# A change to a kernel

A Trainium2 kernel in raw Bass. Each change is traced through the code before it is run; then its result is given, and at the end why.

## The inputs

From the reference program:

~~~python
kernel_name = 'mk_adj_ffn_d2_adj_r2_ed9d74'
~~~

The reference program's inputs, by name, type and shape:

~~~text
x: float32 [16, 512, 128]
adj: float32 [16, 512, 512]
L0_gnn_W: float32 [128, 128]
L0_gnn_b: float32 [128]
L0_ffn_weight: float32 [128, 128]
L0_ffn_bias: float32 [128]
L1_gnn_w_se: float32 [3, 128]
L1_gnn_b_se: float32 [3]
L1_gnn_conv1_w: float32 [128, 128, 1]
L1_gnn_bn1_g: float32 [128]
L1_gnn_bn1_b: float32 [128]
L1_gnn_bn1_m: float32 [128]
L1_gnn_bn1_v: float32 [128]
L1_gnn_conv2_w: float32 [128, 128, 17]
L1_gnn_bn2_g: float32 [128]
L1_gnn_bn2_b: float32 [128]
L1_gnn_bn2_m: float32 [128]
L1_gnn_bn2_v: float32 [128]
L1_gnn_w_msg: float32 [128, 128]
L1_gnn_b_msg: float32 [128]
L1_gnn_w_ih: float32 [384, 256]
L1_gnn_b_ih: float32 [384]
L1_gnn_w_hh: float32 [384, 128]
L1_gnn_b_hh: float32 [384]
L1_ffn_ln_w: float32 [128]
L1_ffn_ln_b: float32 [128]
L1_ffn_W: float32 [128, 128]
L1_ffn_b: float32 [128]
~~~

## The kernel

This version passes the check below. Parts that the changes do not touch are left out, as marked.

~~~python
from contextlib import ExitStack
import concourse.bass as bass
from concourse import mybir
F32 = mybir.dt.float32
BF16 = mybir.dt.bfloat16
F32R = mybir.dt.float32r
ALU = mybir.AluOpType
ACT = mybir.ActivationFunctionType
AX_X = mybir.AxisListType.X
P = 128
B, N, C = 16, 512, 128
# ... lines 12 to 17 stand in the diff
GT = 8
GROUPS = B * NT // GT
GN = GT * P
NSE = 3
QUAD = 32
KD = 3 * QUAD + 3 * NSE
KB = 2 * QUAD + 1
# ... lines 25 to 29 left out
ACT_TILES = (1, 1, 1, 1, 1, 1, 1, 1)
DVE_TILES = (2, 2, 2, 2, 2, 2, 2, 2)
EARLY = 6
def wait(eng, sem, count):
    if not isinstance(count, int) or count > 0:
        eng.wait_ge(sem, count)
def settle(eng, passed):
# ... lines 37 to 42 stand in the diff
          w_ih, b_ih, w_hh, b_hh, ln_w, ln_b, w1, b1, out):
    with ExitStack() as ctx:
        def sb(name, shape, dt=F32):
            return ctx.enter_context(nc.sbuf_tensor(name, shape, dt))
        def sem(name):
            return ctx.enter_context(nc.semaphore(name))
# ... lines 49 to 52 left out
        ident = sb("ident", [P, P])
# ... lines 54 to 60 left out
        def sba(name, shape, dt=F32):
            return phase_a.enter_context(nc.sbuf_tensor(name, shape, dt))
        def split(name, shape):
            return sba(name + "_h", shape, F32R), sba(name + "_l", shape, F32R)
        work = sba("work", [P, 20 * N])
        def piece(first, count):
            return work[:, first * N:(first + count) * N]
        adj_in = [piece(4 * p, 4).rearrange("p (t m) -> p t m", m=N) for p in range(2)]
        adj_t = [piece(8 + 4 * p, 4).rearrange("p (t n) -> p t n", n=N) for p in range(2)]
        edge = piece(16, 4).rearrange("p (t n) -> p t n", n=N)
        conv2_nat = work[:, 12 * N:12 * N + C * TAPS].rearrange("p (i k) -> p i k", k=TAPS)
        nat = tiles(work[:, 12 * N + C * TAPS:20 * N])
        N_W0, N_WF, N_W1, N_MSG, N_IH, N_HH, N_CONV1, N_SE = 0, 1, 2, 3, 4, 10, 13, 14
        CONV2, IH, HH, CONV1 = 0, TAPS, TAPS + 6, TAPS + 9
        NSPLIT = TAPS + 10
        wt = split("wt", [P, NSPLIT, C])
# ... lines 77 to 82 stand in the diff
        part_f = tiles(gates[0:KB, 8 * P:8 * P + 3 * C])
        lnw_row, lnb_row, tmp_w = (gates[:, 8 * P + (3 + j) * C:8 * P + (4 + j) * C] for j in range(3))
        b1_cols = gates[:, 8 * P + 6 * C:8 * P + 6 * C + KB]
        emb_bias = gates[0:1, 8 * P + 7 * C:8 * P + 7 * C + NSE]
        part_bf = sba("part_bf", [KB, 3, C], BF16)
        bcol = sba("bcol", [P, 32])
        bmsg_row = sba("bmsg_row", [P, C])
        emb_vec = sba("emb_vec", [KD, 8])
# ... lines 91 to 97 stand in the diff
        deg = sba("deg", [P, NT])
        deg0 = sba("deg0", [P, 3, NT])
# ... lines 100 to 117 stand in the diff
        u_ring = [sb(f"u_ring{r}", [P, GN])[:] for r in range(2)]
        g_ring = [sb(f"g_ring{r}", [P, GN])[:] for r in range(4)]
        h_ring = [sb(f"h_ring{r}", [P, GN])[:] for r in range(4)]
        g_ring += [sb(f"g_ring{r}", [P, GN])[:] for r in range(4, GROUPS)]
        psum = ctx.enter_context(nc.psum_tensor("psum", [P, 8, N], F32))
        bank = [psum[:, i, :] for i in range(8)]
        TURN_A, TURN_B, TURN_X, TOK, CONV, CHAN, DIST_A, DIST_B = range(8)
# ... lines 125 to 128 left out
        s_wload = sem("s_wload")
# ... lines 130 to 138 left out
        s_wturn = sem("s_wturn")
        s_whigh = sem("s_whigh")
        s_wlow = sem("s_wlow")
# ... lines 142 to 145 left out
        s_in = [sem(f"s_in{p}") for p in range(2)]
# ... lines 147 to 156 left out
        s_xl = sem("s_xl")
        s_xc = sem("s_xc")
        s_q = sem("s_q")
        s_xs = sem("s_xs")
# ... lines 161 to 163 left out
        s_ffn = sem("s_ffn")
        s_x2 = sem("s_x2")
# ... lines 166 to 171 stand in the diff
        s_emb_hi = sem("s_emb_hi")
        s_emb_lo = sem("s_emb_lo")
        s_msg = sem("s_msg")
        s_msg_pre = sem("s_msg_pre")
        s_msg_tok = sem("s_msg_tok")
        s_conv2 = sem("s_conv2")
        s_conv_pre = sem("s_conv_pre")
        s_x_conv = sem("s_x_conv")
        s_x_conv_lo = sem("s_x_conv_lo")
# ... lines 181 to 184 left out
        s_nmp = sem("s_nmp")
# ... lines 186 to 195 left out
        s_n_pre = sem("s_n_pre")
        s_n = sem("s_n")
        s_x_less_n = sem("s_x_less_n")
        s_z_part = sem("s_z_part")
        s_upd = sem("s_upd")
        s_back = sem("s_back")
# ... lines 202 to 217 left out
        s_passed_pool = sem("s_passed_pool")
# ... lines 219 to 227 left out
        (G1, G2, BE1, BE2, M1, M2, V1, V2, BR, BZ, BN_, HR, HZ, HN, SC1, SC2, SH1, SH2, RZB, ZZB, HNB,
# ... lines 229 to 235 left out
        weights = [(nat[:, N_W1, :], w1), (conv2_nat, conv2_w),
                   (nat[:, N_IH:N_IH + 6, :].rearrange("p (j h) i -> p j h i", h=2),
                    w_ih.rearrange("(j o) (h i) -> o j h i", o=C, h=2)),
                   (nat[:, N_HH:N_HH + 3, :], w_hh.rearrange("(j o) i -> o j i", o=C)),
                   (nat[:, N_MSG, :], w_msg), (nat[:, N_CONV1, :], conv1_w.rearrange("o i k -> o (i k)")),
# ... lines 241 to 246 stand in the diff
                .broadcast_to([P, 4, 3, NSE])
        def parts_se(k):
# ... lines 249 to 268 left out
        def loaded(c, q):
            return (c + 2 - q) * 16
        def later(b):
            return b is not None and not (isinstance(b, int) and b == 0)
# ... lines 273 to 289 left out
        def _(sp):
            def load(b, p):
# ... lines 292 to 295 left out
                sp.dma_start(adj_in[p], adj_dram[b]).then_inc(s_in[p], 16)
                sp.dma_start(x_tok[:, graph(b), :], x_dram[b]).then_inc(s_in[p], 16)
# ... lines 298 to 301 left out
            for dst, src in weights:
                sp.dma_start(dst, src).then_inc(s_wload, 16)
            for row, v in ((lnw_row, ln_w), (lnb_row, ln_b), (bmsg_row, b_msg)):
                sp.dma_start(row[:], v.rearrange("(o c) -> o c", o=1).broadcast_to([P, C])).then_inc(s_small, 16)
# ... lines 306 to 317 left out
        def _(pool):
# ... lines 319 to 321 left out
            def vectors():
# ... lines 323 to 325 left out
                def link(ins):
                    count[0] += 1
                    ins.then_inc(s_chain, 1)
# ... lines 329 to 337 left out
                pool.tensor_scalar(bcol[:, HNB:HNB + 1], bcol[:, HN:HN + 1], 0.5, None, ALU.mult).then_inc(s_vectors, 1)
            def rstd(w, n):
                pool.wait_ge(s_stat[w], n + 1)
                settle(pool, s_passed_pool)
                pool.tensor_scalar(ln_ve[:, w, :], ln_stat[:, w, :, 2], 1.0 / C, EPS, ALU.mult, ALU.add).then_inc(s_rs[w], 1)
                pool.wait_ge(s_rs[w], 2 * n + 1)
                pool.tensor_tensor(ln_rs[:, w, :], ln_ve[:, w, :], half_neg[:, 0:NT], ALU.pow).then_inc(s_rs[w], 1)
            def edges(b, p, mt):
                pool.wait_ge(s_exp, 4 * b + mt + 1)
                pool.tensor_tensor(edge[:, mt, :], edge[:, mt, :], adj_t[p][:, mt, :], ALU.mult).then_inc(s_edge_p, 1)
            def slot(it, k):
# ... lines 349 to 358 left out
                pool.tensor_tensor(tiles(h_ring[j % 4])[:, 0:t, :], tiles(g_ring[j])[:, 0:t, :],
                                   spread(f_rs[:, j % 4, 0:t], t, C), ALU.mult).then_inc(f_norm, 1)
# ... lines 361 to 373 stand in the diff
                    rstd(1, c)
                if b is None and c is not None:
                    vectors()
                if l1:
# ... lines 378 to 380 left out
                if later(b):
# ... lines 382 to 384 left out
                if l1:
# ... lines 386 to 388 left out
                if l1:
                    pool.wait_ge(s_x_conv, 2 * b + 2)
                    wait(pool, s_z_ps, b)
                    pool.tensor_tensor(x_conv[1][:], conv_pre[:], x_conv[0][:].bitcast(F32), ALU.subtract).then_inc(s_x_conv_lo, 1)
                if d is not None:
# ... lines 394 to 399 left out
                    pool.tensor_tensor(dinv[:], deg0[:, 2, :], deg0[:, 0, :], ALU.mult).then_inc(s_dinv, 1)
# ... lines 401 to 403 left out
        def _(pe):
# ... lines 405 to 409 left out
            def spread_vectors():
                pe.wait_ge(s_folded1, 1)
                pe.matmul(bank[TURN_A][0:KB, 0:C], b1_cols, ident[:], start=True, stop=True)
                for j in range(8):
                    m = pe.matmul(bank[TURN_A][0:KD, 2 * (C + j):2 * (C + j) + 1],
                                  emb_row[:, j, :, :].rearrange("o q i -> o (q i)")[:, 0:KD],
                                  ident[0:1, 0:1], start=True, stop=True)
                m.then_inc(s_rows, 1)
            def turn_weights(first, last):
                for f in range(first, last):
                    wait(pe, s_wlow, f - 3)
                    for i in range(4 if f < FILLS - 1 else 3):
                        k = 4 * f + i
                        rows = P
                        if f == FILLS - 1:
                            src = nat[:, (N_W1, N_MSG, N_W0)[i], :]
                        elif k < TAPS:
                            src = conv2_nat[:, :, k]
                        elif k < NSPLIT:
                            src = nat[:, k - TAPS + N_IH, :]
                        else:
# ... lines 431 to 436 stand in the diff
                pe.matmul(dst, lhs[0], rhs[0], start=start, stop=False)
                pe.matmul(dst, lhs[0], rhs[1], start=False, stop=False)
                return pe.matmul(dst, lhs[1], rhs[0], start=False, stop=stop)
            def cut(parts, first, count):
                return parts[0][:, first:first + count], parts[1][:, first:first + count]
            def turn(k, n):
                pe.wait_ge(s_norm[k], n + 1)
                for t in range(NT):
                    m = pe.transpose(bank[TURN_X][:, P * t:P * t + P], xh[:, t, :], ident[:])
                m.then_inc(s_turn[k], 1)
            def tokens(dst, lhs, weight, done):
                for t in range(NT):
                    m = pe.matmul(dst[:, C * t:C * t + C], lhs[:, P * t:P * t + P], w_full[:, weight, :], start=True, stop=True)
                m.then_inc(done, 1)
            def aggregate(q, first, last):
                for mt in range(first, last):
                    m = pe.matmul(bank[TURN_B], xs[:, mt, :], adj_t[q][:, mt, :], start=(mt == 0), stop=(mt == NT - 1))
                return m
            def adj_turn(d, p, mt):
                if mt >= 2:
                    pe.wait_ge(s_adjt_even if mt == 2 else s_adjt_odd, 2 * d + 1)
                bk = bank[TURN_A if mt % 2 == 0 else TURN_B]
                for t in range(NT):
                    m = pe.transpose(bk[:, P * t:P * t + P], adj_in[p][:, t, P * mt:P * mt + P], ident[:])
                m.then_inc(s_adj_turned, 1)
            def step(b, p, c, d):
# ... lines 463 to 476 stand in the diff
                    if not l1:
                        return
                    if mt == 0:
                        pe.wait_ge(s_emb_lo, b + 1)
                        wait(pe, s_r, b)
                    if mt == 1:
                        wait(pe, s_z, b)
                    if mt >= 2:
                        pe.wait_ge(s_exp, 4 * b + mt - 1)
                    pe.matmul(bank[DIST_A + mt % 2], emb_m[:, P * mt:P * mt + P], emb_n[:],
                              start=True, stop=True).then_inc(s_dist, 1)
                if l1:
                    if isinstance(b, int) and b == 0:
# ... lines 490 to 493 left out
                    product(bank[CHAN], w(CONV1), cut(xc_s, 0, N)).then_inc(s_conv1, 1)
                    pe.wait_ge(s_xc, b + 1)
                    pe.wait_ge(s_x2, b + 1)
                    tokens(bank[TOK], xc[p], MSG, s_msg)
                if l0:
                    pe.wait_ge(s_xs, c + 1)
                    pe.wait_ge(s_adjt_even, 2 * c + 2)
                    pe.wait_ge(s_adjt_odd, 2 * c + 2)
                    if b is not None:
# ... lines 503 to 514 stand in the diff
                    pe.wait_ge(s_xt[0], c + 1)
                    if l1:
                        pe.wait_ge(s_msg_pre, b + 1)
                    tokens(bank[TOK], xh_t, W0, s_agg)
# ... lines 519 to 542 stand in the diff
                    tokens(bank[TOK], xh_t, WF, s_ffn)
# ... lines 544 to 557 stand in the diff
                        if mt % 2 == 0:
                            pe.wait_ge(s_edge_p, 2 * b + mt // 2 + 1)
                        else:
                            pe.wait_ge(s_edge_v, 2 * b + mt // 2 + 1)
# ... lines 562 to 569 stand in the diff
                    product(bank[DIST_A], w(HH), x_in, stop=False)
                    product(bank[DIST_B], w(HH + 1), x_in, stop=False)
                    if d is not None:
                        pe.wait_ge(s_adjt_odd, 2 * d + 2)
                    elif not l0:
                        pe.wait_ge(s_gh_n, b)
                    product(bank[TURN_B], w(HH + 2), x_in).then_inc(s_ghn_ps, 1)
                    x_c, x_n = cut(x_conv, 0, N), cut(x_nmp, 0, N)
                    pe.wait_ge(s_x_conv, 2 * b + 1)
                    pe.wait_ge(s_x_conv_lo, b + 1)
                    product(bank[DIST_A], w(IH), x_c, start=False, stop=False)
# ... lines 581 to 586 stand in the diff
                    product(bank[DIST_A], w(IH + 1), x_n, start=False).then_inc(s_r_ps, 1)
                    if d is not None:
                        pe.wait_ge(s_adjt_even, 2 * d + 2)
                    else:
                        pe.wait_ge(s_n_pre, b)
                    product(bank[TURN_A], w(IH + 4), x_c, stop=False)
                    product(bank[TURN_A], w(IH + 5), x_n, start=False).then_inc(s_gin_ps, 1)
                if l1:
                    product(bank[DIST_B], w(IH + 3), x_n, start=False).then_inc(s_z_ps, 1)
            steps(pe, step)
            def slot(it, k):
                if not (isinstance(it, int) and it == 0):
                    s = (it - 1) * GROUPS + k
                    pe.wait_ge(f_state, s + 1)
                    if isinstance(it, int) and it == ITERS:
# ... lines 602 to 618 left out
                if before is not None:
# ... lines 620 to 625 left out
                    for t in range(GT):
                        rows = P if t < GT - DVE_TILES[j] else P - 1
# ... lines 628 to 633 left out
        def _(act):
            act.wait_ge(s_wturn0, 1)
            act.activation(w_full[:, W0:W0 + 2, :], tiles(bank[CONV])[:, 0:2, :], ACT.Copy).then_inc(s_wfull, 1)
            def vec(c):
                return bcol[:, c:c + 1]
            def weights_high(first, last):
                for f in range(first, last):
                    act.wait_ge(s_wturn, f + 1)
                    n = min(4, NSPLIT - 4 * f)
                    ins = act.activation(wt[0][:, 4 * f:4 * f + n, :], tiles(bank[CONV + f % 4])[:, 0:n, :], ACT.Copy)
                    if f == FILLS - 2:
                        ins = act.activation(parts_se(0), embedding(), ACT.Copy)
                    ins.then_inc(s_whigh, 1)
                if last < FILLS - 1:
                    return
                act.wait_ge(s_wturn, FILLS)
                act.activation(w1_t[:], bank[CONV + (FILLS - 1) % 4][:, 0:C], ACT.Copy)
# ... lines 651 to 656 stand in the diff
                wait(act, s_edge_v, 2 * (c - 1))
                act.activation(adj_t[q][:, mt, :], bank[TURN_A], ACT.Copy).then_inc(s_adjt_even, 1)
            def exp(b, mt):
                act.wait_ge(s_dist, 4 * b + mt + 1)
                wait(act, s_nmp, b)
                act.activation(edge[:, mt, :], bank[DIST_A + mt % 2], ACT.Exp).then_inc(s_exp, 1)
            def slot(it, k):
# ... lines 664 to 668 left out
                if not (isinstance(it, int) and it == ITERS):
                    if isinstance(it, int) and it == 0:
# ... lines 671 to 678 left out
                if before is not None and ACT_TILES[before[1]]:
# ... lines 680 to 682 left out
                    first = GT - ACT_TILES[j] - DVE_TILES[j]
                    for t in range(first, first + ACT_TILES[j]):
                        ins = act.activation(tiles(h_ring[j % 4])[:, t, :], tiles(g_ring[j])[:, t, :], ACT.Copy,
                                             scale=f_rs[:, j % 4, t:t + 1])
                    ins.then_inc(f_norm_act, 1)
                before = earlier(it, k, LAG_T)
                if before is not None:
                    _, j, s = before
                    act.wait_ge(f_turn, s + 1)
                    act.activation(y_all[:, GT * j:GT * j + GT, :].rearrange("p t c -> p (t c)"),
                                   g_ps[j % 2].rearrange("p h n -> p (h n)"), ACT.Copy).then_inc(f_state, 1)
            def step(b, p, c, d):
                q = 1 - p
                l1 = exists(b)
                l0 = c is not None
# ... lines 698 to 705 stand in the diff
                        for k in range(2):
                            j = 4 * m + 2 * k
                            ins = act.activation(emb_f[m][k][:], bank[CHAN][0:KD, :], ACT.Identity,
                                                 bias=emb_vec[:, j + 1:j + 2], scale=emb_vec[:, j:j + 1])
                        ins.then_inc(s_emb_sg, 1)
                if later(b):
                    act.wait_ge(s_n_pre, b)
                    wait(act, s_upd, b - 1)
                    act.activation(n_act[:], n_pre, ACT.Tanh, bias=vec(BN_)).then_inc(s_n, 1)
                if l0:
                    act.wait_ge(s_q, c + 1)
                    wait(act, s_ffn, c)
                    act.activation(xh_t[:], bank[TURN_B], ACT.Copy).then_inc(s_xt[0], 1)
# ... lines 719 to 721 left out
                if l1:
                    wait(act, s_dist, 4 * b)
# ... lines 724 to 729 stand in the diff
                    if b is None:
                        weights_high(0, 4)
                    act.wait_ge(s_turn[1], c + 1)
                    act.wait_ge(s_agg, c + 1)
                    act.activation(xh_t[:], bank[TURN_X], ACT.Copy, bias=1.0).then_inc(s_xt[1], 1)
                    if b is None:
                        weights_high(4, FILLS - 1)
                if l1:
# ... lines 738 to 744 left out
                if l1:
                    act.wait_ge(s_conv_pre, b + 1)
                    wait(act, s_z_ps, b)
                    act.activation(x_conv[0][:], conv_pre[:], ACT.Relu, bias=vec(SH2)).then_inc(s_x_conv, 1)
                    act.wait_ge(s_x_conv, 2 * b + 1)
                    act.activation(conv_pre[:], conv_pre[:], ACT.Relu, bias=vec(SH2)).then_inc(s_x_conv, 1)
                if ends(b, B - 1):
                    slot(0, 2)
                if l1:
                    act.wait_ge(s_nmp, b + 1)
                    act.activation(x_nmp[0][:], bank[CHAN], ACT.Copy).then_inc(s_x_nmp, 1)
                if d is not None:
                    adjt_even(d, p, 2)
                if l1:
                    act.wait_ge(s_ghn_ps, b + 1)
                    wait(act, s_rh, b)
                    act.activation(gh_n, bank[TURN_B], ACT.Identity, bias=vec(HNB), scale=0.5).then_inc(s_gh_n, 1)
                if ends(b, B - 1):
                    slot(0, 3)
                if l0:
                    act.wait_ge(s_turn[2], c + 1)
                    if later(b):
# ... lines 767 to 772 stand in the diff
                if l1:
                    act.wait_ge(s_z_ps, b + 1)
                    wait(act, s_z_part, b)
                    act.activation(gate_z, bank[DIST_B], ACT.Tanh, bias=vec(ZZB), scale=0.5).then_inc(s_z, 1)
# ... lines 777 to 779 left out
        def _(dve):
            count = [0]
            def link(ins):
                count[0] += 1
                ins.then_inc(s_fold, 1)
                dve.wait_ge(s_fold, count[0])
            def vec(c):
                return bcol[:, c:c + 1]
            dve.memset(half_neg[:], -0.5)
            dve.memset(f_stat[:], C * EPS)
            dve.memset(ident[:], 1.0).then_inc(s_const, 1)
            dve.memset(ones_bf[:], 1.0)
            dve.memset(bias1[:], 0.0)
# ... lines 793 to 799 stand in the diff
            link(ins)
            dve.wait_ge(s_first, 16 * 4)
            first = nat[:, N_W0:N_W0 + 2, :]
            link(dve.tensor_reduce(bcol[:, T0:T0 + 2], first, AX_X, ALU.add))
            link(dve.tensor_tensor(bcol[:, U0:U0 + 2], bcol[:, B0:B0 + 2], bcol[:, T0:T0 + 2], ALU.subtract))
            link(dve.tensor_scalar(bcol[:, T0:T0 + 2], bcol[:, U0:U0 + 2], 1.0 / C, None, ALU.mult))
            dve.tensor_tensor(first, first, spread(bcol[:, T0:T0 + 2], 2, C), ALU.add).then_inc(s_folded0, 1)
            def fold():
                w1_nat = nat[:, N_W1, :]
                dve.wait_ge(s_small, 16 * NSMALL)
                dve.wait_ge(s_wload, 16 * NWEIGHTS)
                link(dve.tensor_tensor(tmp_w, w1_nat, lnb_row, ALU.mult))
                dve.tensor_tensor(w1_nat, w1_nat, lnw_row, ALU.mult)
                link(dve.tensor_reduce(vec(FB1), tmp_w, AX_X, ALU.add))
                link(dve.tensor_reduce(vec(B0), w1_nat, AX_X, ALU.add))
                dve.tensor_tensor(vec(FB1), vec(FB1), vec(B1), ALU.add)
                link(dve.tensor_scalar(vec(BF), vec(B0), -1.0 / C, None, ALU.mult))
                link(dve.tensor_scalar(w1_nat, w1_nat, vec(BF), float(C) ** 0.5, ALU.add, ALU.mult))
                dve.wait_ge(s_wturn0, 1)
                link(dve.tensor_scalar(nat[:, N_W0, :], w1_nat, w1_nat[:, C - 1:C], None, ALU.subtract))
                dve.tensor_copy(nat[:, N_W0, C - 1:C], vec(FB1))
                for r in range(3):
                    dve.tensor_copy(b1_cols[:, 32 * r:32 * r + 1], vec(FB1))
                for j, t, scale in EMB_BIAS:
                    ins = dve.tensor_scalar(emb_row[:, j, :, NSE * t:NSE * t + NSE],
                                            emb_bias.rearrange("o (q i) -> o q i", q=1).broadcast_to([1, 4, NSE]),
                                            scale, None, ALU.mult)
                ins.then_inc(s_folded1, 1)
            def weights_low(first, last):
                for f in range(first, last):
                    dve.wait_ge(s_whigh, f + 1)
                    n = min(4, NSPLIT - 4 * f)
                    ins = dve.tensor_tensor(wt[1][:, 4 * f:4 * f + n, :], tiles(bank[CONV + f % 4])[:, 0:n, :],
                                            wt[0][:, 4 * f:4 * f + n, :].bitcast(F32), ALU.subtract)
# ... lines 834 to 849 stand in the diff
                link(dve.tensor_tensor(part_f[:, 2, :], part_f[:, 1, :], part_bf[:, 1, :], ALU.subtract))
                link(dve.tensor_copy(part_bf[:, 2, :], part_f[:, 2, :]))
                for t in range(NT):
                    for r in range(3):
                        dve.tensor_copy(bias1[32 * r:32 * r + 1, t, :], part_bf[32 * r:32 * r + 1, r, :])
            def x_graph(b):
                return x_tok[:, graph(b), :]
            def stats(w, n):
                settle(dve, s_passed_dve)
                for t in range(0, NT, 2):
                    ins = dve.bn_stats(ln_stat[:, w, t:t + 2, :].rearrange("p t v -> p (t v)"),
                                       x_tok[:, bass.ds(n * NT + t, 2), :].rearrange("p t c -> p c t"))
                ins.then_inc(s_stat[w], 1)
            def degree(d, p):
                dve.wait_ge(s_in[p], loaded(d, p))
                wait(dve, s_dinv, 2 * d)
                dve.tensor_reduce(deg[:], adj_in[p], AX_X, ALU.add).then_inc(s_deg, 1)
                dve.wait_ge(s_deg, 3 * d + 1)
                dve.tensor_scalar(deg0[:, 0, :], deg[:], 0.0, None, ALU.not_equal).then_inc(s_deg, 1)
                dve.scalar_tensor_tensor(out=deg0[:, 1, :], in0=deg[:], scalar=0.0, in1=deg[:],
                                         op0=ALU.is_equal, op1=ALU.add).then_inc(s_deg, 1)
            def norm(w, n):
                dve.wait_ge(s_rs[w], 2 * n + 2)
                if w == 0:
# ... lines 874 to 879 stand in the diff
                    dst = xh[:, t:t + 1, :] if w < 3 else y_all[:, bass.ds(n * NT + t, 1), :]
                    ins = dve.tensor_scalar(dst, x_tok[:, bass.ds(n * NT + t, 1), :], ln_stat[:, w, t, 1:2],
                                            ln_rs[:, w, t:t + 1], ALU.subtract, ALU.mult)
                ins.then_inc(s_norm[w], 1)
            def adjt_odd(c, q, mt):
                dve.wait_ge(s_adj_turned, 4 * c + mt + 1)
                wait(dve, s_edge_p, 2 * (c - 1))
                dve.tensor_copy(adj_t[q][:, mt, :], bank[TURN_B]).then_inc(s_adjt_odd, 1)
            def edges(b, p, mt):
                dve.wait_ge(s_exp, 4 * b + mt + 1)
                dve.tensor_tensor(edge[:, mt, :], edge[:, mt, :], adj_t[p][:, mt, :], ALU.mult).then_inc(s_edge_v, 1)
            def slot(it, k):
                before = earlier(it, k, LAG_A)
                if before is not None:
# ... lines 894 to 896 left out
                    for t in range(GT - DVE_TILES[j], GT):
                        ins = dve.tensor_scalar(tiles(h_ring[j % 4])[:, t, :], tiles(g_ring[j])[:, t, :],
                                                f_stat[:, j % 4, 0, t, 1:2], f_rs[:, j % 4, t:t + 1],
                                                ALU.subtract, ALU.mult)
                    ins.then_inc(f_norm_dve, 1)
                before = earlier(it, k, LAG_S)
                if before is not None:
# ... lines 904 to 907 left out
                    for q in range(GT // 2):
                        both = g_ring[j][:, 2 * C * q:2 * C * q + 2 * C].rearrange("p (o c) -> p c o", o=2)
                        ins = dve.bn_stats(f_stat[:, j % 4, 0, 2 * q:2 * q + 2, :].rearrange("p t w -> p (t w)"), both)
                    ins.then_inc(f_bn, 1)
                group = slice(GT * k, GT * k + GT)
                if isinstance(it, int) and it == ITERS:
                    dve.wait_ge(f_mm, (ITERS - 1) * GROUPS + k + 1)
                    dve.tensor_tensor(y_all[:, group, :], x_tok[:, group, :],
                                      y_ps[k % 2].rearrange("p h (t c) -> p (h t) c", c=C), ALU.add).then_inc(f_out, 1)
                else:
# ... lines 918 to 924 left out
                    dve.scalar_tensor_tensor(out=u_ring[k % 2], in0=t_ring[k % 2], scalar=STEP, in1=src,
                                             op0=ALU.mult, op1=ALU.add).then_inc(f_u, 1)
                before = earlier(it, k, LAG_V)
                if before is not None:
# ... lines 929 to 932 left out
                    dve.tensor_reduce(f_var[:, j % 2, :], squares, AX_X, ALU.add).then_inc(f_v, 1)
            def step(b, p, c, d):
                q = 1 - p
                l1 = exists(b)
                l0 = c is not None
                if l0:
# ... lines 939 to 941 left out
                    dve.scalar_tensor_tensor(out=xs[:], in0=xh[:], scalar=1.0, in1=spread(dinv[:], NT, C),
                                             op0=ALU.add, op1=ALU.mult).then_inc(s_xs, 1)
# ... lines 944 to 947 left out
                if d is not None and (b is not None or not l0):
                    degree(d, p)
# ... lines 950 to 963 stand in the diff
                    dve.wait_ge(s_r, b)
                    dve.wait_ge(s_gh_n, b)
                    wait(dve, s_n, b - 1)
                    dve.scalar_tensor_tensor(out=n_pre, in0=gate_r, scalar=1.0, in1=gh_n,
                                             op0=ALU.add, op1=ALU.mult).then_inc(s_rh, 1)
                    dve.wait_ge(s_rh, b)
# ... lines 970 to 983 stand in the diff
                        ins = dve.memset(g_ps[r][3 * QUAD:P, 1, C * (NT - DVE_TILES[r]):], 1.0)
# ... lines 985 to 995 stand in the diff
                    dve.wait_ge(s_agg_scaled, c + 1)
                    dve.scalar_tensor_tensor(out=x_graph(c), in0=agg_tok[:], scalar=0.0, in1=x_graph(c),
# ... lines 998 to 1003 stand in the diff
                if l0:
                    norm(1, c)
# ... lines 1006 to 1008 left out
                if l1:
                    edges(b, p, 1)
                if later(b):
# ... lines 1012 to 1015 left out
                if l1:
                    edges(b, p, 3)
                if later(b):
# ... lines 1019 to 1022 left out
                if l0:
                    dve.wait_ge(s_ffn, c + 1)
                    dve.tensor_tensor(x_graph(c), x_graph(c), tiles(bank[TOK]), ALU.add).then_inc(s_x2, 1)
                    dve.wait_ge(s_x2, c + 1)
# ... lines 1027 to 1035 stand in the diff
                    adjt_odd(d, p, 1)
                if l0 and b is None:
# ... lines 1038 to 1042 left out
                if l0 and b is not None:
# ... lines 1044 to 1046 left out
                if l1:
                    dve.wait_ge(s_x_nmp, b + 1)
                    wait(dve, s_z_ps, b)
                    dve.tensor_tensor(x_nmp[1][:], bank[CHAN], x_nmp[0][:].bitcast(F32), ALU.subtract).then_inc(s_x_nmp_lo, 1)
                if ends(b, B - 1):
                    slot(0, 3)
                if l0:
                    dve.wait_ge(s_xt[2], c + 1)
                    dve.tensor_tensor(xc_s[1][:], xc[q][:], xc_s[0][:].bitcast(F32), ALU.subtract).then_inc(s_xl, 1)
# ... lines 1056 to 1061 stand in the diff
_INS = ['x', 'adj', 'L0_gnn_W', 'L0_gnn_b', 'L0_ffn_weight', 'L0_ffn_bias', 'L1_gnn_w_se', 'L1_gnn_b_se',
        'L1_gnn_conv1_w', 'L1_gnn_bn1_g', 'L1_gnn_bn1_b', 'L1_gnn_bn1_m', 'L1_gnn_bn1_v', 'L1_gnn_conv2_w',
# ... lines 1064 to 1086 left out
~~~

## The check

Each version is built for the chip and then run in the instruction-level simulator with its race detector on. The run must end, and the outputs must be finite and agree with the reference within bounds. A version can fail by a data race, a semaphore race, a deadlock, NaN or inf, wrong values, a read of memory that it has not written, or a refusal by the build. The simulator fills memory that was never written with NaN and refuses most reads of bytes that still belong to an earlier tile.

## Change 1, to the kernel above

~~~diff
--- before.py
+++ after.py
@@ -12,6 +12,9 @@
 NT = N // P
 TAPS = 17
 HALO = TAPS // 2
+PHASE = N // 2 + HALO
+EDGE = HALO // 2 - 1
+INNER = N // 2 + 1
 EPS = 1e-5
 ITERS = 30
 STEP = 0.01
@@ -37,6 +40,8 @@
     eng.sem_inc(passed, 1)
 def tiles(ap):
     return ap.rearrange("p (t c) -> p t c", c=C)
+def phases(ap):
+    return ap.rearrange("p (m s) -> p s m", s=2)
 def spread(col, n, width):
     return col.rearrange("p (t o) -> p t o", o=1).broadcast_to([P, n, width])
 def build(nc, x, adj, w0, b0, wf, bf, w_se, b_se, conv1_w, bn1, conv2_w, bn2, w_msg, b_msg,
@@ -77,6 +82,7 @@
         W0, WF, MSG = range(3)
         w_full = sba("w_full", [P, 3, C])
         wse = split("wse", [P, 4, QUAD])
+        wsum = split("wsum", [P, HALO, C])
         gates = sba("gates", [P, 4 * N])
         gate_r, gate_z, gh_n, n_pre = (gates[:, N * j:N * j + N] for j in range(4))
         emb_row = gates[0:1, 0:8 * P].rearrange("o (j q i) -> o j q i", j=8, q=4)
@@ -91,7 +97,9 @@
         ln_stat = sba("ln_stat", [P, 4, NT, 3])
         ln_ve = sba("ln_ve", [P, 4, NT])
         ln_rs = sba("ln_rs", [P, 4, NT])
-        xh = sba("xh", [P, NT, C])
+        xh_mem = sba("xh_mem", [P, 2 * PHASE])
+        xh = tiles(xh_mem[:, 0:N])
+        diff = xh_mem[:].rearrange("p (s j) -> p s j", s=2)
         xh_t = sba("xh_t", [P, N])
         xc = [sba(f"xc{p}", [P, N]) for p in range(2)]
         xc_s = split("xc_s", [P, N])
@@ -100,18 +108,17 @@
         dinv = sba("dinv", [P, NT])
         xs = sba("xs", [P, NT, C])
         agg_tok = sba("agg_tok", [P, NT, C])
-        h_full = sba("h_full", [P, N])
-        h_pad = split("h_pad", [P, N + 2 * HALO])
+        h_full = sba("h_full", [P, N + 2 * HALO])
+        h_odd = split("h_odd", [P, PHASE])
+        diff_s = split("diff_s", [P, 2, PHASE])
         emb_m = sba("emb_m", [KD, N], F32R)
         emb_n = sba("emb_n", [KD, N], F32R)
         emb_f = [[sba(f"emb_f{w}{k}", [KD, N]) for k in range(2)] for w in range(2)]
-        msg_pre = sba("msg_pre", [P, NT, C])
         msg_tok = sba("msg_tok", [P, NT, C])
         conv_pre = sba("conv_pre", [P, N])
         x_conv = split("x_conv", [P, N])
         x_nmp = split("x_nmp", [P, N])
         n_act = sba("n_act", [P, N])
-        x_less_n = sba("x_less_n", [P, N])
         upd = sba("upd", [P, N])
         phase_a.close()
         t_ring = [sb(f"t_ring{r}", [P, GN])[:] for r in range(2)]
@@ -166,6 +173,12 @@
         s_conv1 = sem("s_conv1")
         s_h1 = sem("s_h1")
         s_h1_lo = sem("s_h1_lo")
+        s_sums = sem("s_sums")
+        s_diff = sem("s_diff")
+        s_diff_hi = sem("s_diff_hi")
+        s_diff_lo = sem("s_diff_lo")
+        s_common = sem("s_common")
+        s_common_read = sem("s_common_read")
         s_emb = sem("s_emb")
         s_emb_sg = sem("s_emb_sg")
         s_emb_v = sem("s_emb_v")
@@ -241,6 +254,8 @@
                    (nat[0:NSE, N_SE, :], w_se)]
         NWEIGHTS = len(weights)
         FILLS = 8
+        SUM_FILLS = 2
+        sum_nat = [tiles(conv_pre[:]), tiles(n_act[:])]
         def embedding():
             at = 3 * C
             return bank[CONV + (FILLS - 2) % 4][:, at:at + NSE].rearrange("p (q t i) -> p q t i", q=1, t=1) \
@@ -361,13 +376,26 @@
             def step(b, p, c, d):
                 l1 = exists(b)
                 if l1:
+                    pool.wait_ge(s_h1, 2 * b + 1)
+                    if c is not None:
+                        pool.wait_ge(s_xs, c + 1)
+                    inner = slice(EDGE, EDGE + INNER)
+                    odd = phases(h_full[:])[:, 1, inner]
+                    for k in range(2):
+                        even = phases(h_full[:, 2 * k:2 * k + 2 * (EDGE + INNER)])[:, 0, inner]
+                        ins = pool.tensor_tensor(diff[:, k, inner], even, odd, ALU.subtract)
+                    ins.then_inc(s_diff, 1)
+                    pool.wait_ge(s_diff_hi, b + 1)
+                    pool.tensor_tensor(diff_s[1][:, :, inner], diff[:, :, inner], diff_s[0][:, :, inner].bitcast(F32),
+                                       ALU.subtract).then_inc(s_diff_lo, 1)
                     for w in range(2):
                         pool.wait_ge(s_emb_sg, 2 * b + w + 1)
                         pool.tensor_tensor(emb_f[w][0][:], emb_f[w][0][:], emb_f[w][1][:], ALU.mult).then_inc(s_emb_v, 1)
-                    pool.wait_ge(s_msg_pre, b + 1)
-                    wait(pool, s_nmp, b)
-                    settle(pool, s_passed_pool)
-                    pool.tensor_scalar(msg_tok[:], msg_pre[:], 0.0, None, ALU.max).then_inc(s_msg_tok, 1)
+                if b is None and c is not None:
+                    pool.wait_ge(s_wload, 16 * NWEIGHTS)
+                    for k in range(SUM_FILLS):
+                        even, odd = (conv2_nat[:, :, 8 * k + h:8 * k + h + 7:2].rearrange("p i t -> p t i") for h in range(2))
+                        pool.tensor_tensor(sum_nat[k], even, odd, ALU.add).then_inc(s_sums, 1)
                 if b is None:
                     rstd(0, d)
                 if c is not None:
@@ -431,6 +459,14 @@
                             src, rows = nat[0:NSE, N_SE, :], NSE
                         m = pe.transpose(bank[CONV + f % 4][:, C * i:C * i + rows], src, ident[0:rows, 0:rows])
                     m.then_inc(s_wturn, 1)
+            def turn_sums():
+                for k in range(SUM_FILLS):
+                    f = FILLS + k
+                    pe.wait_ge(s_sums, k + 1)
+                    pe.wait_ge(s_wlow, f - 3)
+                    for i in range(4):
+                        m = pe.transpose(bank[CONV + f % 4][:, C * i:C * i + C], sum_nat[k][:, i, :], ident[:])
+                    m.then_inc(s_wturn, 1)
             def w(j):
                 return wt[0][:, j, :], wt[1][:, j, :]
             def product(dst, lhs, rhs, start=True, stop=True):
@@ -463,14 +499,32 @@
                 q = 1 - p
                 l1 = exists(b)
                 l0 = c is not None
+                def turn_adjacency(first, last):
+                    if first == 0:
+                        pe.wait_ge(s_in[p], loaded(d, p))
+                        if later(b):
+                            pe.wait_ge(s_n_pre, b)
+                    for mt in range(first, last):
+                        adj_turn(d, p, mt)
+                def common():
+                    if isinstance(b, int) and b == 0:
+                        pe.wait_ge(s_wlow, FILLS - 1 + SUM_FILLS)
+                    pe.wait_ge(s_h1_lo, b + 1)
+                    for i in range(HALO + 1):
+                        weight = (wsum[0][:, i, :], wsum[1][:, i, :]) if i < HALO else w(CONV2 + TAPS - 1)
+                        m = product(bank[TURN_X][:, 0:N // 2], weight, cut(h_odd, i, N // 2), start=(i == 0), stop=(i == HALO))
+                    m.then_inc(s_common, 1)
                 def conv2(first, last):
                     if not l1:
                         return
                     if first == 0:
-                        pe.wait_ge(s_h1_lo, b + 1)
+                        pe.wait_ge(s_diff_lo, b + 1)
                         wait(pe, s_conv_pre, b)
                     for k in range(first, last):
-                        m = product(bank[CONV], w(CONV2 + k), cut(h_pad, k, N), start=(k == 0), stop=(k == TAPS - 1))
+                        phase, i = (0, k) if k <= HALO else (1, k - HALO - 1)
+                        moving = [x[:, phase, i:i + N // 2] for x in diff_s]
+                        m = product(bank[CONV][:, N // 2 * phase:N // 2 * phase + N // 2], w(CONV2 + 2 * i + phase), moving,
+                                    start=(i == 0), stop=(i == HALO - phase))
                     if last == TAPS:
                         m.then_inc(s_conv2, 1)
                 def dist(mt):
@@ -503,12 +557,13 @@
                         wait(pe, s_gh_n, b)
                     aggregate(q, 0, 2)
                 if l1:
-                    pe.wait_ge(s_h1, b + 1)
+                    pe.wait_ge(s_h1, 2 * b + 2)
                     product(bank[CHAN][0:KD, :], [x[:].rearrange("p q i -> p (q i)")[:, 0:KD] for x in wse],
                             cut(xc_s, 0, N)).then_inc(s_emb, 1)
                 if l0:
                     aggregate(q, 2, NT).then_inc(s_q, 1)
-                conv2(0, 4)
+                if l1:
+                    common()
                 if l0:
                     if b is None:
                         pe.wait_ge(s_wfull, 1)
@@ -519,24 +574,28 @@
                     if b is None:
                         spread_vectors()
                         turn_weights(0, 4)
-                conv2(4, 8)
+                conv2(0, 7)
                 if later(b):
+                    if l1:
+                        pe.wait_ge(s_common_read, b + 1)
                     pe.wait_ge(s_upd, b)
                     if not l1:
                         pe.wait_ge(s_x3, b - 1)
                     for t in range(NT):
                         m = pe.transpose(bank[TURN_X][:, C * t:C * t + C], upd[:, P * t:P * t + P], ident[:])
                     m.then_inc(s_back, 1)
+                conv2(7, 15)
                 dist(0)
                 dist(1)
-                conv2(8, 15)
+                if d is not None and b is not None:
+                    turn_adjacency(0, 2)
                 if l0:
                     if later(b):
                         pe.wait_ge(s_x3, b)
                     turn(1, c)
+                conv2(15, 16)
                 dist(2)
                 dist(3)
-                conv2(15, 16)
                 if l0:
                     pe.wait_ge(s_xt[1], c + 1)
                     pe.wait_ge(s_agg_scaled, c + 1)
@@ -544,14 +603,10 @@
                     if b is None:
                         turn_weights(4, FILLS)
                 conv2(16, TAPS)
-                if d is not None:
-                    if b is None and l0:
+                if d is not None and b is None:
+                    if l0:
                         pe.wait_ge(s_rows_read, 1)
-                    pe.wait_ge(s_in[p], loaded(d, p))
-                    if later(b):
-                        pe.wait_ge(s_n_pre, b)
-                    adj_turn(d, p, 0)
-                    adj_turn(d, p, 1)
+                    turn_adjacency(0, 2)
                 if l1:
                     pe.wait_ge(s_msg_tok, b + 1)
                     for mt in range(NT):
@@ -562,8 +617,7 @@
                         m = pe.matmul(bank[CHAN], msg_tok[:, mt, :], edge[:, mt, :], start=(mt == 0), stop=(mt == NT - 1))
                     m.then_inc(s_nmp, 1)
                 if d is not None:
-                    adj_turn(d, p, 2)
-                    adj_turn(d, p, 3)
+                    turn_adjacency(2, NT)
                 if l1:
                     x_in = cut(xc_s, 0, N)
                     pe.wait_ge(s_exp, 4 * b + 4)
@@ -581,6 +635,8 @@
                     product(bank[DIST_B], w(IH + 2), x_c, start=False, stop=False)
                 if l0:
                     turn(2, c)
+                    if b is None:
+                        turn_sums()
                 if l1:
                     pe.wait_ge(s_x_nmp, b + 1)
                     pe.wait_ge(s_x_nmp_lo, b + 1)
@@ -651,6 +707,10 @@
                 act.activation(w1c_t[:], bank[CONV + (FILLS - 1) % 4][:, 2 * C:3 * C], ACT.Copy)
                 act.activation(w_full[:, MSG, :], bank[CONV + (FILLS - 1) % 4][:, C:2 * C], ACT.Copy).then_inc(s_whigh, 1)
                 act.wait_ge(s_vectors, 1)
+            def sums_high():
+                for k in range(SUM_FILLS):
+                    act.wait_ge(s_wturn, FILLS + k + 1)
+                    act.activation(wsum[0][:, 4 * k:4 * k + 4, :], tiles(bank[CONV + (FILLS + k) % 4]), ACT.Copy).then_inc(s_whigh, 1)
             def adjt_even(c, q, mt):
                 act.wait_ge(s_adj_turned, 4 * c + mt + 1)
                 wait(act, s_edge_p, 2 * (c - 1))
@@ -698,8 +758,11 @@
                 if l1:
                     act.wait_ge(s_conv1, b + 1)
                     wait(act, s_conv2, b)
-                    act.activation(h_full[:], bank[CHAN], ACT.Relu, bias=vec(SH1), scale=vec(SC1))
-                    act.activation(h_pad[0][:, HALO:HALO + N], bank[CHAN], ACT.Relu, bias=vec(SH1), scale=vec(SC1)).then_inc(s_h1, 1)
+                    act.activation(h_full[:, HALO:HALO + N], bank[CHAN], ACT.Relu, bias=vec(SH1), scale=vec(SC1)).then_inc(s_h1, 1)
+                    act.activation(h_odd[0][:, EDGE + 1:EDGE + INNER], phases(bank[CHAN])[:, 1, :], ACT.Relu,
+                                   bias=vec(SH1), scale=vec(SC1)).then_inc(s_h1, 1)
+                    act.wait_ge(s_diff, b + 1)
+                    act.activation(diff_s[0][:, :, EDGE:EDGE + INNER], diff[:, :, EDGE:EDGE + INNER], ACT.Copy).then_inc(s_diff_hi, 1)
                     act.wait_ge(s_emb, b + 1)
                     wait(act, s_emb_lo, b)
                     for m in range(2):
@@ -724,6 +787,9 @@
                     for m, emb in enumerate((emb_m, emb_n)):
                         act.wait_ge(s_emb_v, 2 * b + m + 1)
                         act.activation(emb[:], emb_f[m][0][:], ACT.Copy).then_inc(s_emb_hi, 1)
+                    act.wait_ge(s_msg_pre, b + 1)
+                    wait(act, s_nmp, b)
+                    act.activation(msg_tok[:], msg_tok[:], ACT.Relu).then_inc(s_msg_tok, 1)
                     exp(b, 0)
                     exp(b, 1)
                 if l0:
@@ -767,6 +833,8 @@
                         act.wait_ge(s_x_less_n, b)
                     act.activation(xc[q][:], bank[TURN_X], ACT.Copy).then_inc(s_xc, 1)
                     act.activation(xc_s[0][:], bank[TURN_X], ACT.Copy).then_inc(s_xt[2], 1)
+                    if b is None:
+                        sums_high()
                 if l1:
                     act.wait_ge(s_r_ps, b + 1)
                     act.activation(gate_r, bank[DIST_A], ACT.Tanh, bias=vec(RZB), scale=0.5).then_inc(s_r, 1)
@@ -793,7 +861,9 @@
             dve.memset(b1_cols, 0.0)
             for k in range(2):
                 dve.memset(wse[k][:].bitcast(F32), 0.0)
-                dve.memset(h_pad[k][:].bitcast(F32), 0.0)
+                dve.memset(h_odd[k][:].bitcast(F32), 0.0)
+                dve.memset(diff_s[k][:].bitcast(F32), 0.0)
+            dve.memset(h_full[:], 0.0)
             link(dve.memset(emb_row, 0.0))
             for j, t, value in EMB_CONST:
                 ins = dve.memset(emb_row[:, j, :, NSE * t:NSE * t + NSE], value)
@@ -834,16 +904,22 @@
                     if f == FILLS - 2:
                         ins = dve.tensor_tensor(parts_se(1), embedding(), parts_se(0).bitcast(F32), ALU.subtract)
                     ins.then_inc(s_wlow, 1)
+            def sums_low():
+                for k in range(SUM_FILLS):
+                    dve.wait_ge(s_whigh, FILLS + k + 1)
+                    dve.tensor_tensor(wsum[1][:, 4 * k:4 * k + 4, :], tiles(bank[CONV + (FILLS + k) % 4]),
+                                      wsum[0][:, 4 * k:4 * k + 4, :].bitcast(F32), ALU.subtract).then_inc(s_wlow, 1)
             def take_rows():
                 dve.wait_ge(s_rows, 1)
                 dve.tensor_copy(emb_vec[:], bank[TURN_A][0:KD, 2 * C:2 * C + 16].rearrange("p (j o) -> p j o", o=2)[:, :, 0])
                 dve.tensor_copy(part_f[:, 0, :], bank[TURN_A][0:KB, 0:C]).then_inc(s_rows_read, 1)
-            def split_bias():
+            def ready():
                 dve.wait_ge(s_whigh, FILLS)
                 dve.wait_ge(s_wlow, FILLS - 1)
                 dve.wait_ge(s_vectors, 1)
                 dve.wait_ge(s_rows_read, 1)
                 dve.sem_inc(s_ready, 1)
+            def split_bias():
                 link(dve.tensor_copy(part_bf[:, 0, :], part_f[:, 0, :]))
                 link(dve.tensor_tensor(part_f[:, 1, :], part_f[:, 0, :], part_bf[:, 0, :], ALU.subtract))
                 link(dve.tensor_copy(part_bf[:, 1, :], part_f[:, 1, :]))
@@ -874,6 +950,7 @@
                     wait(dve, s_turn[2], n)
                 elif w == 1:
                     dve.wait_ge(s_xs, n + 1)
+                    wait(dve, s_diff_lo, n)
                 elif w == 2:
                     dve.wait_ge(s_turn[1], n + 1)
                 for t in range(NT):
@@ -950,14 +1027,15 @@
                     if b is None:
                         stats(0, d)
                 if l1:
-                    dve.wait_ge(s_h1, b + 1)
+                    dve.wait_ge(s_h1, 2 * b + 2)
                     wait(dve, s_conv2, b)
-                    dve.tensor_tensor(h_pad[1][:, HALO:HALO + N], h_full[:], h_pad[0][:, HALO:HALO + N].bitcast(F32),
+                    inner = slice(EDGE + 1, EDGE + INNER)
+                    dve.tensor_tensor(h_odd[1][:, inner], phases(h_full[:])[:, 1, inner], h_odd[0][:, inner].bitcast(F32),
                                       ALU.subtract).then_inc(s_h1_lo, 1)
                 if l1:
                     dve.wait_ge(s_msg, b + 1)
-                    wait(dve, s_msg_tok, b)
-                    dve.tensor_tensor(msg_pre[:], tiles(bank[TOK]),
+                    wait(dve, s_nmp, b)
+                    dve.tensor_tensor(msg_tok[:], tiles(bank[TOK]),
                                       bmsg_row[:].rearrange("p (o c) -> p o c", o=1).broadcast_to([P, NT, C]),
                                       ALU.add).then_inc(s_msg_pre, 1)
                 if later(b):
@@ -970,14 +1048,14 @@
                     dve.wait_ge(s_gin_ps, b)
                     dve.tensor_tensor(n_pre, n_pre, bank[TURN_A], ALU.add).then_inc(s_n_pre, 1)
                     dve.wait_ge(s_n, b)
-                    dve.tensor_tensor(x_less_n[:], xc[q][:], n_act[:], ALU.subtract).then_inc(s_x_less_n, 1)
+                    wait(dve, s_back, b - 1)
+                    dve.tensor_tensor(upd[:], xc[q][:], n_act[:], ALU.subtract).then_inc(s_x_less_n, 1)
                     dve.wait_ge(s_x_less_n, b)
                     dve.wait_ge(s_z, b)
-                    dve.scalar_tensor_tensor(out=x_less_n[:], in0=gate_z, scalar=1.0, in1=x_less_n[:],
+                    dve.scalar_tensor_tensor(out=upd[:], in0=gate_z, scalar=1.0, in1=upd[:],
                                              op0=ALU.add, op1=ALU.mult).then_inc(s_z_part, 1)
                     dve.wait_ge(s_z_part, b)
-                    wait(dve, s_back, b - 1)
-                    dve.scalar_tensor_tensor(out=upd[:], in0=x_less_n[:], scalar=0.5, in1=n_act[:],
+                    dve.scalar_tensor_tensor(out=upd[:], in0=upd[:], scalar=0.5, in1=n_act[:],
                                              op0=ALU.mult, op1=ALU.add).then_inc(s_upd, 1)
                 if ends(b, B):
                     for r in range(2):
@@ -985,11 +1063,12 @@
                     ins.then_inc(s_ones, 1)
                     slot(0, 4)
                 if l1:
-                    dve.wait_ge(s_emb_hi, 2 * b + 2)
-                    for m, emb, first, last in ((0, emb_m, 2, 4), (1, emb_n, 1, 2), (1, emb_n, 3, 4)):
-                        rows = slice(QUAD * first, min(QUAD * last, KD))
-                        ins = dve.tensor_tensor(emb[rows, :], emb_f[m][0][rows, :], emb[rows, :].bitcast(F32), ALU.subtract)
-                    ins.then_inc(s_emb_lo, 1)
+                    dve.wait_ge(s_common, b + 1)
+                    wait(dve, s_x_conv_lo, b)
+                    dve.scalar_tensor_tensor(out=phases(conv_pre[:]),
+                                             in0=bank[TURN_X][:, 0:N // 2].rearrange("p (s m) -> p s m", s=1).broadcast_to([P, 2, N // 2]),
+                                             scalar=vec(SC2), in1=phases(xc[p][:]), op0=ALU.mult,
+                                             op1=ALU.add).then_inc(s_common_read, 1)
                 if l0:
                     dve.wait_ge(s_agg, c + 1)
                     dve.tensor_tensor(agg_tok[:], tiles(bank[TOK]), spread(dinv[:], NT, C), ALU.mult).then_inc(s_agg_scaled, 1)
@@ -998,6 +1077,12 @@
                                              op0=ALU.max, op1=ALU.add).then_inc(s_x1, 1)
                     dve.wait_ge(s_x1, c + 1)
                     stats(1, c)
+                if l1:
+                    dve.wait_ge(s_emb_hi, 2 * b + 2)
+                    for m, emb, first, last in ((0, emb_m, 2, 4), (1, emb_n, 1, 2), (1, emb_n, 3, 4)):
+                        rows = slice(QUAD * first, min(QUAD * last, KD))
+                        ins = dve.tensor_tensor(emb[rows, :], emb_f[m][0][rows, :], emb[rows, :].bitcast(F32), ALU.subtract)
+                    ins.then_inc(s_emb_lo, 1)
                 if later(b):
                     dve.wait_ge(s_back, b)
                     dve.tensor_tensor(x_graph(b - 1), x_graph(b - 1), tiles(bank[TURN_X]), ALU.add).then_inc(s_x3, 1)
@@ -1027,9 +1112,10 @@
                     stats(2, c)
                 if l1:
                     dve.wait_ge(s_conv2, b + 1)
-                    wait(dve, s_x_conv_lo, b)
-                    dve.scalar_tensor_tensor(out=conv_pre[:], in0=bank[CONV], scalar=vec(SC2), in1=xc[p][:],
-                                             op0=ALU.mult, op1=ALU.add).then_inc(s_conv_pre, 1)
+                    dve.wait_ge(s_common_read, b + 1)
+                    dve.scalar_tensor_tensor(out=phases(conv_pre[:]), in0=bank[CONV].rearrange("p (s m) -> p s m", s=2),
+                                             scalar=vec(SC2), in1=phases(conv_pre[:]), op0=ALU.mult,
+                                             op1=ALU.add).then_inc(s_conv_pre, 1)
                 if ends(b, B - 1):
                     slot(0, 2)
                 if d is not None:
@@ -1056,6 +1142,8 @@
                 if d is not None:
                     norm(0, d)
                     if b is None and l0:
+                        ready()
+                        sums_low()
                         split_bias()
             steps(dve, step)
             slots(dve, slot)
~~~

### Trace

**1. Hunks in order.**
- Constants: PHASE=256+8=264, EDGE=3, INNER=257. A `phases` view is added.
- Buffers: wsum is added; xh moves into xh_mem, shared with diff. h_full grows to 528, and h_pad becomes h_odd and diff_s. msg_pre and x_less_n go.
- Semaphores: s_sums, s_diff, s_diff_hi, s_diff_lo, s_common, s_common_read. sum_nat lies in conv_pre and n_act.
- Pool: forms diff, its low part and the weight sums; loses the msg relu.
- PE: turn_sums, common, conv2 by phase, earlier adjacency turns, back gated by s_common_read.
- ACT: sums_high, odd phase, diff high, msg relu.
- DVE: memsets, ready split from split_bias, sums_low, common read, upd in place, emb_lo later, conv_pre in two parts.

**2. Is the arithmetic right?** With padded even and odd samples he and ho, y[2m] needs w[2i]·he[m+i] + w[2i+1]·ho[m+i], and y[2m+1] needs w[2i]·ho[m+i] + w[2i+1]·he[m+i+1]. `common` gives (w[2i]+w[2i+1])·ho[m+i] for i=0..7, plus w[16]·ho[m+8]. The remainders are w[2i](he[j]−ho[j]) with nine taps and w[2i+1](he[j+1]−ho[j]) with eight.
- `phase, i = (0, k) if k <= HALO else (1, k - HALO - 1)` gives k=0..8 as phase 0 and k=9..16 as phase 1, i=0..7. Weight `2 * i + phase` ends at 16 and 15.
- Stop is at i=8 and i=7. The phase 1 start clears the bits of the whole bank, but phase 0 is complete and its data stays, as the Trainium skill's PSUM page says.

**3. Edges.** Real samples are padded 8..519, so he and ho are nonzero at 4..259. diff0 is nonzero on 4..259 and diff1 on 3..259. `inner = slice(EDGE, EDGE + INNER)` is 3..259, 257 wide. For k=1 the even slice is h_full[2:522], inside 528. h_odd 4..259 matches 256 outputs. The rest is zeroed by `dve.memset(h_odd[k]...)`, `dve.memset(diff_s[k]...)` and `dve.memset(h_full[:], 0.0)`. The values agree.

**4. Does diff collide with xh?** Pool waits `s_xs, c + 1` before writing, so norm(0,c) has been consumed. ACT reads diff before s_diff_hi, Pool before s_diff_lo, and `wait(dve, s_diff_lo, n)` with n=c=b+1 holds norm(1,c) until graph b is done. At c=None the last reader was turn(2) in the previous step, before conv1 and s_h1. Those orders hold.

**5. Weight sums: source lifetime.** conv2_nat covers work words 6144..8319, under adj_t[1] (6144..8191) and edge. adj_t[1] is first written for d=1 in the step with b=None, c=0. PE there runs turn(1,0) before turn_adjacency(0,2); turn(1,0) needs s_norm[1], which needs Pool's rstd(1,0), issued after the sums. Each Pool core takes its instructions in order and completion needs all eight, so the read precedes the overwrite. The slices 8k, 8k+2, 8k+4, 8k+6 and their odd partners give four taps per k.

**6. Weight sums: counters.** Fills 0..6 raise s_wlow to 7; s_whigh reaches 8 and s_wturn 8. turn_sums has f=8 and 9: it waits s_wlow 5 and 6, matching the earlier users f=4 and f=5 of the same banks. ACT waits s_wturn 9 and 10, DVE waits s_whigh 9 and 10, and s_wlow ends at 9, which is what `pe.wait_ge(s_wlow, FILLS - 1 + SUM_FILLS)` asks. There is no count error and no cycle: Pool needs only s_wload.

**7. Weight sums: when are the banks released?** CONV is bank 4, so f=8 uses bank 4 (CONV) and f=9 uses bank 5 (CHAN). CONV is next written by conv2 at b=0, after `common` waited for s_wlow 9, so it is safe. CHAN is next written by `product(bank[CHAN], w(CONV1), cut(xc_s, 0, N))`, near the start of step b=0 and ahead of `common`. The wait for 9 comes too late for it.

What else holds conv1? Its weights depend on s_ready and its operand on s_xl. DVE raises s_xl before norm(0,d), then runs
`ready()`, `sums_low()`, `split_bias()`.
ready waits `s_whigh, FILLS` (8) and `s_wlow, FILLS - 1` (7), then increments s_ready. Neither count includes a sum fill. So s_ready can rise while ACT still has `tiles(bank[CONV + (FILLS + k) % 4])` for k=1 to read, and always before DVE reads CHAN for `wsum[1][:, 4:8, :]`.

**8. Following that to the instructions.** After turn_sums PE has no printed wait on s_whigh 10 or s_wlow 9 before conv1. ACT copies xc and xc_s, then runs sums_high; DVE's s_xl follows s_xt[2], which precedes sums_high. DVE after ready subtracts from CONV, then reads 512 columns of CHAN. On s_ready PE starts the three conv1 products, whose first has start=True and overwrites CHAN on all partitions. The DVE read of f=9 and the PE write have no order, nor has the ACT read. The PSUM page says such a pair in one bank and quadrant collides and is not arbitrated.

Lines 490 to 493, ahead of conv1, are left out. They are unchanged from the passing version, where s_wlow stopped at 7 and s_whigh at 8, so a wait there on those counters cannot cover the new reads. Some other semaphore raised by DVE after sums_low cannot be excluded, but none printed suits.

**9. TURN_X.** common writes it after the xc_s copies, which conv1's operand needs. Back waits `s_common_read, b + 1`. At b=0 turn(1,c) waits s_norm[1], issued by DVE after the common read. This bank is ordered.

**10. conv_pre, n_act, upd, msg_tok.** sum_nat is read by turn_sums before `common` can pass, and DVE writes conv_pre only after s_common; n_act is written from b=1. The common read waits s_x_conv_lo b, and its second use waits s_common_read. upd waits s_back b−1, and its in-place operations wait s_x_less_n and s_z_part. msg_tok is rewritten after s_nmp b. Nothing is open there.

**11. Deadlock by the moved blocks.** DVE: h1_lo, msg_pre, update, common, aggregation, stats(1), emb_lo, back. PE: emb, common, W0 tokens, conv2(0,7), back, dist, adjacency turns, turn(1). Each wait looks to something earlier on the other queue: s_emb_lo needs ACT's emb_hi, which needs Pool's products after diff_lo, which needs ACT's diff_hi before s_emb. The early turns wait s_n_pre for TURN_A, and TURN_B was freed by s_xt[0]. No cycle appears.

**12. Space.** Growth is 2048+528+1056+32−1024−1056=1584 words, about 6.2 KiB. The total cannot be formed because lines 54 to 60 and others are left out.

**13. Weighing.** Values, counts and queue order hold. The one open place is CHAN at the first step with b=0: f=9 is read by ACT and DVE while conv1 is released by a semaphore that waits for neither of those reads. It needs no rare schedule, since DVE's read always follows s_ready in its own queue. The forecast is a data race on that PSUM bank, with the left-out waits before conv1 as the main doubt and space the lesser one.

Verdict before the run: it fails with a data race (chance of passing: 27 in 100).

### Result

The version failed with a data race.

~~~text
PsumBankConflict: PSUM bank conflict (core 0): PE WRITE(psum) and the earlier Activation READ(psum) both use PSUM bank 5, partitions 0-31, and nothing orders them: the earlier instruction is Activation instruction #22 and engine PE is only synchronized with Activation instructions through #20.
Prior Instruction I-2456 : ACT Activation wait:S[s_wturn]>=10 out=[dt.float32r@wsum_h_set+512:[[1024, 128], [1, 512]]] in=[dt.float32@psum_set+2560:[[4096, 128], [1, 512]], 0, 1, 0] func=ActivationFunctionType.Copy  update:S[s_whigh]++1
Current Instruction I-768 :  PE Matmult wait:S[s_xl]>=1 out=[dt.float32@psum_set+2560:[[4096, 128], [1, 512]]] in=[dt.float32r@xc_s_h_set:[[512, 128], [1, 512]], dt.float32r@wt_h_set+3328:[[3456, 128], [1, 128]]] start_tensor_calc=True stop_tensor_calc=False tile_size=(128, 128) tile_position=(0, 0) 
~~~

## Trying a fix

Steps 7 and 8 of the trace found this fault. Activation I-2456, which waits `s_wturn` 10, is the f=9 read of CHAN, bank 5; PE I-768, with `s_xl` 1, is the first conv1 product. PE must await `s_wlow` 9 before conv1; moving the wait from `common` covers both banks' readers.

~~~diff
--- before.py
+++ after.py
@@ -508,6 +508,4 @@
                         adj_turn(d, p, mt)
                 def common():
-                    if isinstance(b, int) and b == 0:
-                        pe.wait_ge(s_wlow, FILLS - 1 + SUM_FILLS)
                     pe.wait_ge(s_h1_lo, b + 1)
                     for i in range(HALO + 1):
@@ -546,4 +544,6 @@
                     pe.wait_ge(s_xl, b + 1)
                     wait(pe, s_x_nmp_lo, b)
+                    if isinstance(b, int) and b == 0:
+                        pe.wait_ge(s_wlow, FILLS - 1 + SUM_FILLS)
                     product(bank[CHAN], w(CONV1), cut(xc_s, 0, N)).then_inc(s_conv1, 1)
                     pe.wait_ge(s_xc, b + 1)
~~~

The ninth `s_wlow` follows the DVE read of bank 5, which itself waited `s_whigh` 10 and hence the ACT read, so both precede conv1. The count is reached in the step with b=None, whose sums need nothing from conv1, so no cycle arises. `common` stays covered by PE order. No space is added. The remaining risk is a second fault in the reordered steady state, or wrong values, that this early conflict hid. Chance of passing: 77 in 100.

The patched version passed the check.

The patch cures the fault: with conv1 held for `s_wlow` 9, the check passes; the patched version was not run on a chip. It gives up no overlap of conv1 that was allowed: with f=9 in `CHAN`, the first conv1 may not start before both reads of that fill are done. PE's work queued behind conv1 is held with it. "PE must await `s_wlow` 9" is too narrow: moving `sums_low()` ahead of `ready()` and raising `ready()`'s counts to 10 and 9 would order them too, provided that PE waits for `s_ready` before the first conv1; that wait is in no printed line.

## Why change 1 failed

The deciding rule is the PSUM page's: two engines in one bank and quadrant must be ordered by semaphore. Before the change, `CHAN`'s last fill was f=5, which `s_wlow` 7 covers. The page says that colliding reads mostly return wrong data. By the code, a conv1 that finished ahead of the reads would put its output into `wsum`. Results on a chip could therefore be wrong; no chip run is shown.

The trace in hindsight. The forecast was right. Steps 7 and 8 decided it, and they hold. Step 8 rested partly on the left-out lines before conv1; the result settles that they hold no sufficient order. The DVE read that step 8 also names is not in the message, but in the code it follows `ready()` on the same queue and was just as unordered; the patched version's wait covers it too. Step 12 left the space total open; the failing version reached the simulator, so its build accepted it.

To carry over. When a change adds fills to a PSUM bank used during setup, find the next write to each bank by another engine, and check that it is ordered after the new reads, directly or through other waits. A wait that stands only before a later matmul does not order it.
